# A change to a kernel

A Trainium2 kernel in raw Bass. Each change is traced through the code before it is run; then its result is given, and at the end why.

## The inputs

The reference program's inputs, by name, type and shape:

~~~text
L0_attn_x: float32 [2, 4096, 256]
L0_attn_sin: float32 [1024, 16]
L0_attn_cos: float32 [1024, 16]
L0_attn_decay: float32 [16, 2, 1]
L0_attn_Wq: float32 [256, 256]
L0_attn_Wv: float32 [256, 256]
L0_attn_Wo: float32 [256, 256]
L0_attn_Wg: float32 [256, 256]
L0_attn_ln_g: float32 [256]
L0_attn_ln_b: float32 [256]
L0_ffn_gate_W: float32 [256, 8]
L0_ffn_W1: float32 [8, 256, 512]
L0_ffn_b1: float32 [8, 512]
L0_ffn_W2: float32 [8, 512, 256]
L0_ffn_b2: float32 [8, 256]
~~~

## The kernel

This version passes the check below. Parts that the changes do not touch are left out, as marked.

~~~python
from contextlib import ExitStack
import concourse.bass as bass
from concourse import mybir
F32 = mybir.dt.float32
F16 = mybir.dt.float16
U32 = mybir.dt.uint32
I32 = mybir.dt.int32
ALU = mybir.AluOpType
ACT = mybir.ActivationFunctionType
AX_X = mybir.AxisListType.X
P = 128
D = 256
DC = D // P
E = 8
HID = 512
HC = HID // P
TOKENS = 8192
BLK = 512
NB = TOKENS // BLK
BLOCKS_PER_SEQ = 8
S = BLK // P
TILE = 256
TS = TILE // P
REGION = TOKENS + TILE
TILES = (2 * TOKENS + E * (TILE - 1)) // TILE
ROW = 528
ROWF = ROW // 2
META = 2 * D // 2
NO_TOKEN = 20000.0
WSCALE = 64.0
LN_EPS = 1e-05
W_Q, W_V, W_G, W_O = range(4)
def wait(eng, sem, value, beside=None):
    if not isinstance(value, int) or value > 0:
        if beside is not None and not isinstance(value, int):
            eng.wait_ge(*beside)
        eng.wait_ge(sem, value)
def build_attend(nc, io, keep):
# ... lines 39 to 41 left out
    with ExitStack() as ctx:
        def sb(name, shape, dt):
            return ctx.enter_context(nc.sbuf_tensor(name, shape, dt))
        def sem(name):
            return ctx.enter_context(nc.semaphore(name))
        ident = sb("ident", [P, P], F32)
        tri_ones = sb("tri_ones", [P, 2, P], F16)
        count_acc = sb("count_acc", [P, E], F16)
# ... lines 50 to 75 left out
        row = [sb(f"row_{u}", [P, S, ROWF], F32) for u in range(2)]
        x1_new = [sb(f"x1_new_{u}", [P, S * D], F32) for u in range(2)]
        x1T = sb("x1T", [P, DC * BLK], F32)
        wf32 = sb("wf32", [P, DC * HID], F32)
        bn_y = sb("bn_y", [P, S, 6], F32)
# ... lines 81 to 95 left out
        ps_a = ctx.enter_context(nc.psum_tensor("ps_a", [P, 3 * BLK], F32))
        ps_b = ctx.enter_context(nc.psum_tensor("ps_b", [P, 3 * BLK], F32))
        ps_t = ctx.enter_context(nc.psum_tensor("ps_t", [P, 2 * BLK], F32))
        vqg = [ps_a, ps_b]
        ps_n = ps_t[:, 0:E]
        yT = ps_a[:, 0:2 * BLK]
        ps_logits = ps_a[:, 2 * BLK:2 * BLK + S * E]
# ... lines 103 to 115 left out
        projected = sem("projected")
        silu_done = sem("silu_done")
        scanned = sem("scanned")
        y_done = sem("y_done")
        carried = sem("carried")
        y_by_token = sem("y_by_token")
# ... lines 122 to 135 left out
        out_projected = sem("out_projected")
        residual = sem("residual")
        x1_done = sem("x1_done")
        row_hi = sem("row_hi")
        row_lo = sem("row_lo")
        x1_by_channel = sem("x1_by_channel")
        x1T_done = sem("x1T_done")
        routed = sem("routed")
        top_done = sem("top_done")
        top_kept = sem("top_kept")
        index_done = sem("index_done")
        chosen_done = sem("chosen_done")
        onehot_done = sem("onehot_done")
        mask_done = sem("mask_done")
        summed = sem("summed")
        counted = sem("counted")
        pos_done = sem("pos_done")
        pos_read = sem("pos_read")
        picked_done = sem("picked_done")
        slots_done = sem("slots_done")
        meta_done = sem("meta_done")
        token_next = sem("token_next")
        wf_scaled = sem("wf_scaled")
        wf_hi_done = sem("wf_hi_done")
        wf_lo_done = sem("wf_lo_done")
        slots_of = sb("slots_of", [P, E], F32)
        tiles_i = sb("tiles_i", [P, E], I32)
        tiles_of = sb("tiles_of", [P, E], F32)
        tiles_to = sb("tiles_to", [P, E], F32)
        skip_rows = sb("skip_rows", [P, E], F32)
        tail_f = sb("tail_f", [P, E], F32)
        tail_i = sb("tail_i", [P, E], I32)
        NT = NB * S
        at = TS * ROWF
        blank = gate[0][:, 0:at].rearrange("p (s w) -> p s w", s=TS)
        offset_f = gate[0][:, at:at + TILES]
        total = gate[0][:, at + TILES:at + TILES + NT]
        inv = gate[0][:, at + TILES + NT:at + TILES + 2 * NT]
        behind = gate[1][:, 0:TILES * E].rearrange("p (t e) -> p t e", e=E)
        prob = gate[1][:, TILES * E:TILES * E + 2 * NT].rearrange("p (t k) -> p t k", k=2)
        skipped = yn[:, 0:TILES * E].rearrange("p (t e) -> p t e", e=E)
        dif = x1T[:, 0:NT * E].rearrange("p (t e) -> p t e", e=E)
        total_slots = sem("total_slots")
        tail_done = sem("tail_done")
        table_step = sem("table_step")
        blanked = sem("blanked")
        dif_done = sem("dif_done")
        exp_done = sem("exp_done")
        N_PAR = 12
        def pipeline(eng, step):
            for i in range(4):
                step(i // 2, i % 2, True, i >= 1, i >= 2, i >= 3)
            with eng.Fori(2, NB // 2 - 1) as j:
                for u in range(2):
                    step(j, u, True, True, True, True)
            for u in range(2):
                step(NB // 2 - 1, u, True, True, True, True)
            step(NB // 2, 0, False, True, True, True)
            step(NB // 2, 1, False, False, True, True)
            step(NB // 2 + 1, 0, False, False, False, True)
        block = ctx.enter_context(nc.Block())
        @block.sync
        def _(sp):
            def keep_x1(b, u):
                sp.dma_start(x1[:, bass.ds(b * S * D, S * D)], x1_new[u][:, :]).then_inc(x1_kept[u], 16)
            def load(j, u):
                i = 2 * j + u
                wait(sp, x_hi, i - 1)
                wait(sp, x_lo, i - 1)
                sp.dma_start(xT32[u][:, :], io["xT"][i]).then_inc(xT_in[u], 16)
                if not (isinstance(i, int) and i == 0):
                    load_tokens(i - 1, 1 - u)
            def load_tokens(b, u):
                wait(sp, x1_done, b - 1)
                sp.dma_start(x_tok[u][:, :].rearrange("p (s d) -> p s d", s=S),
                             io["x_tok"][b]).then_inc(xtok_in[u], 16)
                if not (isinstance(b, int) and b < 2):
                    keep_x1(b - 2, u)
            load(0, 0)
            for dst, src in ((lam[:, :], io["lam"]), (keep_state[:, :], io["keep_state"]),
                             (ln_gb[:, :, :], io["ln_gb"]), (ident[:, :], io["ident"]),
                             (tri_ones[:, :, :], io["tri_ones"]), (iota_e[:, :], io["iota_e"]),
                             (region_base[:, :], io["region_base"]), (token0[:, :], io["token0"]),
                             (gate_w[:, :, :], io["gate_w"]), (tile_iota[:, :], io["tile_iota"]),
                             (keep["ident16"][:, :], io["ident16"]), (keep["b1"][:, :], io["b1"])):
                sp.dma_start(dst, src).then_inc(par_in, 16)
            for i in range(1, 4):
                load(i // 2, i % 2)
            with sp.Fori(2, NB // 2) as j:
                for u in range(2):
                    load(j, u)
            load_tokens(NB - 1, 1)
            for u in range(2):
                sp.wait_ge(x1_done, NB - 1 + u)
                keep_x1(NB - 2 + u, u)
            sp.wait_ge(tail_done, 1)
            for e in range(E):
                first = sp.value_load(tail_i[0:1, e:e + 1], min_val=0, max_val=E * REGION - TILE)
                sp.dma_start(region[bass.ds(first, TILE), :].rearrange("(s p) w -> p s w", p=P),
                             blank.bitcast(F16)).then_inc(blanked, 16)
            sp.dma_start(region[E * REGION:E * REGION + TILE, :].rearrange("(s p) w -> p s w", p=P),
                         blank.bitcast(F16)).then_inc(blanked, 16)
            for u in range(2):
                sp.wait_ge(x1_kept[u], 16 * NB // 2)
            sp.wait_ge(blanked, 16 * (E + 1))
        @block.tensor
        def _(pe):
            pe.wait_ge(wa_lo_done, 2)
            def project(c, parts=(0, 1, 2)):
                for n in parts:
                    w = (W_V, W_Q, W_G)[n]
                    dst = vqg[c][:, n * BLK:(n + 1) * BLK]
                    m = 0
                    for k in range(DC):
                        for a, b in ((wa_hi, xT_hi), (wa_lo, xT_hi), (wa_hi, xT_lo)):
                            last = nc.tensor.matmul(dst, a[:, w, k, c * P:(c + 1) * P], b[:, k, :],
                                                    start=(m == 0), stop=(m == 3 * DC - 1))
                            m += 1
                if 2 in parts:
                    last.then_inc(projected, 1)
            def enter(i):
                wait(pe, x_hi, i + 1)
                wait(pe, x_lo, i + 1)
                wait(pe, y_done, 2 * i - 1)
                project(1, (0,))
            enter(0)
            project(1, (1,))
            pe.wait_ge(par_in, 16 * N_PAR)
            pe.wait_ge(set_done, 1)
            def step(j, u, now, prev, prev2, prev3):
                i = 2 * j + u
                more = now and not (isinstance(i, int) and i == NB - 1)
                if now:
                    wait(pe, silu_done, 2 * i - 1)
                    project(1, (2,))
                if prev:
                    wait(pe, y_normed, i)
                    wait(pe, residual, i - 1)
                    for c in range(DC):
                        for s in range(S):
                            last = nc.tensor.transpose(
                                ps_t[:, c * BLK + s * P:c * BLK + (s + 1) * P],
                                yn[:, s * D + c * P:s * D + (c + 1) * P], ident[:, :])
                    last.then_inc(yn_by_channel, 1)
                if now:
                    wait(pe, silu_done, 2 * i)
                    project(0, (0, 1))
                if prev3:
                    wait(pe, mask_done, i - 2)
                    wait(pe, counted, i - 3)
                    for s in range(S):
                        dst = ps_pos[:, s * E:(s + 1) * E]
                        nc.tensor.matmul(dst, tri_ones[:, 0, :], mask[:, s, :], start=True, stop=False)
                        for before in range(s):
                            nc.tensor.matmul(dst, tri_ones[:, 1, :], mask[:, before, :], start=False, stop=False)
                        last = nc.tensor.matmul(dst, tri_ones[:, 1, :], count_acc[:, :], start=False, stop=True)
                    last.then_inc(pos_done, 1)
                if now:
                    if prev3:
                        wait(pe, pos_read, i - 2)
                    project(0, (2,))
                if prev:
                    wait(pe, zlo_done, 2 * i - 1)
                    for s in range(S):
                        m = 0
                        for c in range(DC):
                            for a, b in ((z_hi, wa_hi), (z_hi, wa_lo), (z_lo, wa_hi)):
                                if s == 0 and c == 1 and m == 3:
                                    wait(pe, zhi_done, 2 * i)
                                if s == 0 and c == 1 and a is z_lo:
                                    wait(pe, zlo_done, 2 * i)
                                last = nc.tensor.matmul(ps_t[:, s * D:(s + 1) * D], a[:, c, s * P:(s + 1) * P],
                                                        b[:, W_O, c, :], start=(m == 0), stop=(m == 3 * DC - 1))
                                m += 1
                    last.then_inc(out_projected, 1)
                if now:
                    wait(pe, y_done, 2 * i + 2)
                    for s in range(S):
                        for c in range(DC):
                            last = nc.tensor.transpose(yT[:, s * D + c * P:s * D + (c + 1) * P],
                                                       y[:, c, s * P:(s + 1) * P], ident[:, :])
                    last.then_inc(y_by_token, 1)
                if more:
                    enter(i + 1)
                if prev2:
                    wait(pe, x1_done, i - 1)
                    if prev:
                        wait(pe, residual, i)
                    for c in range(DC):
                        for s in range(S):
                            last = nc.tensor.transpose(
                                ps_t[:, c * BLK + s * P:c * BLK + (s + 1) * P],
                                x1_new[u][:, s * D + c * P:s * D + (c + 1) * P], ident[:, :])
                    last.then_inc(x1_by_channel, 1)
                if more:
                    project(1, (1,))
                if prev2:
                    wait(pe, x1T_done, i - 1)
                    if now:
                        wait(pe, silu_done, 2 * i + 2)
                    if not now:
                        wait(pe, pos_read, i - 2)
                    for s in range(S):
                        for c in range(DC):
                            last = nc.tensor.matmul(ps_logits[:, s * E:(s + 1) * E],
                                                    x1T[:, c * BLK + s * P:c * BLK + (s + 1) * P],
                                                    gate_w[:, c, :], start=(c == 0), stop=(c == DC - 1))
                    last.then_inc(routed, 1)
            pipeline(pe, step)
            pe.wait_ge(counted, NB)
            nc.tensor.matmul(ps_n, tri_ones[:, 1, :], count_acc[:, :], start=True,
                             stop=True).then_inc(total_slots, 1)
        @block.vector
        def _(dve):
            v = nc.vector
            v.memset(carry[:, :], 0.0)
            v.memset(count_acc[:, :], 0.0)
            v.memset(half_pow[:, :], -0.5)
            v.memset(eps[:, :], LN_EPS)
            v.memset(minus_one[:, :], -1.0)
            v.memset(blk[:, :], float(BLK))
            v.memset(ones_e[:, :], 1.0)
            for u in range(2):
                last = v.memset(row[u][:, :, :], 0.0)
            last.then_inc(set_done, 1)
            for h in range(2):
                dve.wait_ge(wa_hi_done, h + 1)
                v.scalar_tensor_tensor(out=wa_lo[:, :, h, :], in0=wa32[h], scalar=WSCALE,
                                       in1=wa_hi[:, :, h, :], op0=ALU.mult,
                                       op1=ALU.subtract).then_inc(wa_lo_done, 1)
            dve.wait_ge(par_in, 16 * N_PAR)
            def split_x(b, u):
                wait(dve, x_hi, b + 1)
                wait(dve, projected, 2 * b)
                v.tensor_tensor(xT_lo[:, :, :], xT32[u][:, :].rearrange("p (c t) -> p c t", c=DC),
                                xT_hi[:, :, :], ALU.subtract).then_inc(x_lo, 1)
            def retain(i, u, c):
                n = 1 - c
                wait(dve, projected, 2 * i + n + 1)
                wait(dve, carried, 2 * i + n - 1)
                if n == 0:
                    wait(dve, y_by_token, i)
                v.tensor_tensor_scan(y[:, c, :], lam[:, c:c + 1].broadcast_to([P, BLK]),
                                     vqg[c][:, 0:BLK], carry[:, c:c + 1], ALU.mult,
                                     ALU.add).then_inc(scanned, 1)
                wait(dve, scanned, 2 * i + n + 1)
                v.tensor_scalar(carry[:, c:c + 1], y[:, c, BLK - 1:BLK], keep_state[:, bass.ds(i + 1, 1)], None,
                                ALU.mult).then_inc(carried, 1)
                wait(dve, carried, 2 * i + n + 1)
                v.scalar_tensor_tensor(out=y[:, c, :], in0=vqg[c][:, BLK:2 * BLK],
                                       scalar=1.0 / (WSCALE * WSCALE), in1=y[:, c, :],
                                       op0=ALU.mult, op1=ALU.mult).then_inc(y_done, 1)
            split_x(0, 0)
            def step(j, u, now, prev, prev2, prev3):
                i = 2 * j + u
                b = i - 2
                if now:
                    retain(i, u, 1)
                if prev3:
                    wait(dve, pos_done, b)
                    v.tensor_tensor(position[:, :, :], ps_pos.rearrange("p (s e) -> p s e", s=S),
                                    region_base[:, :].unsqueeze(1).broadcast_to([P, S, E]),
                                    ALU.add).then_inc(pos_read, 1)
                if prev:
                    wait(dve, silu_done, 2 * i)
                    for c in range(DC):
                        half = slice(c * BLK, (c + 1) * BLK)
                        wait(dve, affine, 2 * i - 1 + c)
                        v.tensor_tensor(yn[:, half], yn[:, half], gate[1 - u][:, half], ALU.mult).then_inc(z_done, 1)
                if prev3:
# ... lines 406 to 411 left out
                    wait(dve, picked_done, b)
                    with nc.allow_low_precision("row numbers are whole and below 2^24"):
                        v.tensor_reduce(slot[1 - u][:, :, :], picked[:, :, :, :], AX_X, ALU.add).then_inc(slots_done, 1)
                if prev:
                    wait(dve, out_projected, i - 1)
                    for c in range(DC):
# ... lines 418 to 420 left out
                if now:
                    retain(i, u, 0)
                    if not (isinstance(i, int) and i == NB - 1):
                        split_x(i + 1, 1 - u)
                if prev:
                    wait(dve, out_projected, i)
                    wait(dve, xtok_in[1 - u], 16 * (j + u))
                    t = x_tok[1 - u]
                    v.scalar_tensor_tensor(out=t[:, :], in0=ps_t[:, :], scalar=1.0 / WSCALE, in1=t[:, :],
                                           op0=ALU.mult, op1=ALU.add).then_inc(residual, 1)
                if now:
                    wait(dve, rstd_y, i)
# ... lines 433 to 439 left out
                    last.then_inc(stats_y, 1)
                if prev:
                    wait(dve, rstd_x, i - 1)
                    wait(dve, residual, i)
                    for s in range(S):
                        last = v.bn_stats(bn_x[:, s, :], t[:, s * D:(s + 1) * D])
# ... lines 446 to 449 left out
                    last.then_inc(stats_x, 1)
                if prev2:
                    rowh = row[u][:, :, :].bitcast(F16)
                    def row_low(s):
                        return v.tensor_tensor(rowh[:, s, D:2 * D], x1_new[u][:, s * D:(s + 1) * D],
                                               rowh[:, s, 0:D], ALU.subtract)
                    wait(dve, routed, b + 1)
# ... lines 457 to 486 left out
            def link(ins):
                steps[0] += 1
                ins.then_inc(table_step, 1)
                dve.wait_ge(table_step, steps[0])
# ... lines 491 to 525 left out
        def _(act):
# ... lines 527 to 529 left out
            for h in range(2):
                act.wait_ge(wa_in[h], 16)
                a.activation(wa_hi[:, :, h, :], wa32[h], ACT.Copy, scale=WSCALE).then_inc(wa_hi_done, 1)
            def split_x(b, u, loads):
                wait(act, xT_in[u], 16 * loads)
                wait(act, projected, 2 * b)
                a.activation(xT_hi[:, :, :], xT32[u][:, :].rearrange("p (c t) -> p c t", c=DC),
                             ACT.Copy).then_inc(x_hi, 1)
            split_x(0, 0, 1)
            def step(j, u, now, prev, prev2, prev3):
                i = 2 * j + u
                if now:
                    wait(act, projected, 2 * i + 1)
                    wait(act, z_done, 2 * i - 2)
                    a.activation(gate[u][:, BLK:2 * BLK], ps_b[:, 2 * BLK:3 * BLK], ACT.Silu,
                                 scale=1.0 / WSCALE).then_inc(silu_done, 1)
                if prev:
                    wait(act, yn_by_channel, i)
                    wait(act, par_in, 16 * N_PAR)
                    for c in range(DC):
                        a.activation(yn[:, c * BLK:(c + 1) * BLK], ps_t[:, c * BLK:(c + 1) * BLK], ACT.Identity,
                                     scale=ln_gb[:, 0, c:c + 1], bias=ln_gb[:, 1, c:c + 1]).then_inc(affine, 1)
                    wait(act, wf_in, 16 * i)
                    a.activation(wf32[:, :], wf32[:, :], ACT.Copy, scale=WSCALE).then_inc(wf_scaled, 1)
                    wait(act, out_projected, i - 1)
                    for c in range(DC):
                        wait(act, z_done, 2 * i - 1 + c)
                        a.activation(z_hi[:, c, :], yn[:, c * BLK:(c + 1) * BLK], ACT.Copy).then_inc(zhi_done, 1)
                    wait(act, wf_scaled, i)
                    a.activation(wf16[:, bass.ds((i - 1) * 2 * DC * HID, DC * HID)], wf32[:, :],
                                 ACT.Copy).then_inc(wf_hi_done, 1)
                if now:
                    wait(act, projected, 2 * i + 2)
                    a.activation(gate[u][:, 0:BLK], ps_a[:, 2 * BLK:3 * BLK], ACT.Silu,
                                 scale=1.0 / WSCALE).then_inc(silu_done, 1)
                    if not (isinstance(i, int) and i == NB - 1):
                        split_x(i + 1, 1 - u, j + u + 1)
                if prev2:
                    wait(act, rstd_x, i - 1)
                    wait(act, x1_by_channel, i - 3)
                    wait(act, row_lo, i - 3)
                    wait(act, x1_kept[u], 16 * (j - 1))
                    for s in range(S):
                        last = a.activation(x1_new[u][:, s * D:(s + 1) * D], x_tok[u][:, s * D:(s + 1) * D],
                                            ACT.Identity, scale=rs_x[:, 1, s:s + 1], bias=rs_x[:, 2, s:s + 1])
                    last.then_inc(x1_done, 1)
                    wait(act, x1_done, i - 1)
                    wait(act, scattered[u], 128 * (j - 1))
                    wait(act, set_done, 1)
                    a.activation(row[u][:, :, :].bitcast(F16)[:, :, 0:D],
                                 x1_new[u][:, :].rearrange("p (s d) -> p s d", s=S),
                                 ACT.Copy).then_inc(row_hi, 1)
                if prev2:
                    wait(act, x1_by_channel, i - 1)
                    wait(act, routed, i - 2)
                    a.activation(x1T[:, :], ps_t[:, :], ACT.Copy).then_inc(x1T_done, 1)
                if now:
                    wait(act, wf_lo_done, i)
                    act.dma_start(wf32[:, :], io["wf"][i]).then_inc(wf_in, 16)
                    wait(act, rstd_y, i + 1)
                    wait(act, zlo_done, 2 * i)
                    for s in range(S):
                        last = a.activation(yn[:, s * D:(s + 1) * D], yT[:, s * D:(s + 1) * D], ACT.Identity,
                                            scale=rs_y[:, 1, s:s + 1], bias=rs_y[:, 2, s:s + 1])
                    last.then_inc(y_normed, 1)
            pipeline(act, step)
            act.wait_ge(dif_done, 1)
            a.activation(dif, dif, ACT.Exp).then_inc(exp_done, 1)
        @block.gpsimd
        def _(pool):
            g = nc.gpsimd
            pool.wait_ge(par_in, 16 * N_PAR)
            pool.wait_ge(set_done, 1)
            zeros_set = (set_done, 1)
            g.tensor_copy(token[:, :], token0[:, :]).then_inc(token_next, 1)
            def rstd(mv, rs, stepped, done, n):
                g.tensor_tensor(rs[:, 2, :], mv[:, :, 0], minus_one[:, :], ALU.mult)
                g.tensor_tensor(rs[:, 0, :], mv[:, :, 1], eps[:, :], ALU.add).then_inc(stepped, 1)
                wait(pool, stepped, 2 * n + 1)
                g.tensor_tensor(rs[:, 1, :], rs[:, 0, :], half_pow[:, :], ALU.pow).then_inc(stepped, 1)
                wait(pool, stepped, 2 * n + 2)
                g.tensor_tensor(rs[:, 2, :], rs[:, 2, :], rs[:, 1, :], ALU.mult).then_inc(done, 1)
            def scatter(u, k):
                for s in range(S):
                    g.indirect_dma_start(region, bass.IndirectOffsetOnAxis(slot[u][:, k, s:s + 1], 0),
                                         row[u][:, s, :].bitcast(F16), None).then_inc(scattered[u], 16)
            def step(j, u, now, prev, prev2, prev3):
                i = 2 * j + u
                b = i - 2
                if prev3:
                    wait(pool, meta_done, b)
                    g.tensor_tensor(token[:, :], token[:, :], blk[:, :], ALU.add).then_inc(token_next, 1)
                    wait(pool, slots_done, b, beside=zeros_set)
                    wait(pool, row_lo, b, beside=zeros_set)
                    scatter(1 - u, 0)
                if prev:
                    wait(pool, wf_hi_done, i)
                    base = (i - 1) * 2 * DC * HID
                    g.tensor_tensor(wf16[:, bass.ds(base + DC * HID, DC * HID)], wf32[:, :],
                                    wf16[:, bass.ds(base, DC * HID)], ALU.subtract).then_inc(wf_lo_done, 1)
                if now:
                    wait(pool, stats_y, i + 1)
                    wait(pool, y_normed, i)
                    rstd(mv_y, rs_y, rstd_y_step, rstd_y, i)
                if prev3:
                    scatter(1 - u, 1)
                if prev:
                    wait(pool, stats_x, i)
                    wait(pool, x1_done, i - 1)
                    rstd(mv_x, rs_x, rstd_x_step, rstd_x, i - 1)
                if prev2:
                    wait(pool, chosen_done, b + 1, beside=zeros_set)
                    g.tensor_copy(m8[:, bass.ds(b * S * E, S * E)],
                                  m8_new[:, :, :].rearrange("p s e -> p (s e)")).then_inc(top_kept, 1)
                    wait(pool, row_hi, b + 1, beside=zeros_set)
                    wait(pool, token_next, b + 1, beside=zeros_set)
                    g.tensor_copy(row[u][:, :, META], token[:, :])
                    g.tensor_copy(row[u][:, :, META + 1], chosen[:, 1, :]).then_inc(meta_done, 1)
            pipeline(pool, step)
            for u in range(2):
                pool.wait_ge(scattered[u], 128 * NB // 2)
def build_experts(nc, io, keep):
# ... lines 652 to 654 left out
    WE = 4 * DC * HID
    with ExitStack() as ctx:
        def sb(name, shape, dt):
            return ctx.enter_context(nc.sbuf_tensor(name, shape, dt))
        def psum(name, shape, dt):
            return ctx.enter_context(nc.psum_tensor(name, shape, dt))
        def sem(name):
            return ctx.enter_context(nc.semaphore(name))
# ... lines 663 to 676 left out
        b2_in = sem("b2_in")
        rows_in = [sem("rows_in_0"), sem("rows_in_1")]
        scattered = [sem("y_scattered_0"), sem("y_scattered_1")]
        x_transposed = sem("x_transposed")
# ... lines 681 to 690 left out
        def pipeline(eng, step):
            for t in range(4):
                step(t // 2, t % 2, True, True)
            with eng.Fori(2, TILES // 2) as j:
                for u in range(2):
                    step(j, u, True, True)
            step(TILES // 2, 0, True, False)
            step(TILES // 2, 1, False, False)
# ... lines 699 to 701 left out
        def _(sp):
            def load(j, u):
                t = 2 * j + u
                wait(sp, x_transposed, t - 1)
                wait(sp, second_done, t - 1)
                first = sp.value_load(offset_i[0:1, bass.ds(t, 1)], min_val=0, max_val=E * REGION)
                sp.dma_start(rows[u][:, :, :].bitcast(F16),
                             region[bass.ds(first, TILE), :].rearrange("(s p) w -> p s w", p=P)
                             ).then_inc(rows_in[u], 16)
            for t in range(4):
                load(t // 2, t % 2)
            with sp.Fori(2, TILES // 2) as j:
                for u in range(2):
                    load(j, u)
            load(TILES // 2, 0)
        @block.tensor
        def _(pe):
            def transpose_rows(t, u, loads):
                wait(pe, rows_in[u], 16 * loads)
                wait(pe, x_copied, t)
                src = rows[u][:, :, :].bitcast(F16)
                for half in range(2):
                    for k in range(DC):
                        for s in range(TS):
                            at = (half * DC + k) * TILE + s * P
                            last = nc.tensor.transpose(ps_x[:, at:at + P],
                                                       src[:, s, half * D + k * P:half * D + (k + 1) * P],
                                                       ident16[:, :])
                last.then_inc(x_transposed, 1)
            transpose_rows(0, 0, 1)
            def step(j, u, now, after):
                t = 2 * j + u
                if now:
                    e = pe.value_load(expert_i[0:1, bass.ds(t, 1)], min_val=0, max_val=E - 1)
                    wait(pe, x_copied, t + 1)
                    wait(pe, relu_done, 2 * (t - 1))
                    for c in range(HC):
                        m = 0
                        for k in range(DC):
                            for wl, xl in ((0, 0), (1, 0), (0, 1)):
                                last = nc.tensor.matmul(
                                    ps_h[u][:, c * TILE:(c + 1) * TILE],
                                    wf16[:, bass.ds(e * WE + (wl * DC + k) * HID + c * P, P)],
                                    xT[u][:, (xl * DC + k) * TILE:(xl * DC + k + 1) * TILE],
                                    start=(m == 0), stop=(m == 3 * DC - 1))
                                m += 1
                        if c % 2:
                            last.then_inc(hidden, 1)
                if after:
                    transpose_rows(t + 1, 1 - u, j + u + 1)
                if not (isinstance(t, int) and t == 0):
                    e = pe.value_load(expert_i[0:1, bass.ds(t - 1, 1)], min_val=0, max_val=E - 1)
                    wait(pe, h_lo_done, t)
                    wait(pe, y_ready, t - 2)
                    for s in range(TS):
                        m = 0
                        for k in range(HC):
                            for hl, wl in ((h_hi, 0), (h_lo, 0), (h_hi, 1)):
                                last = nc.tensor.matmul(
                                    ps_y[1 - u][:, s * D:(s + 1) * D],
                                    hl[1 - u][:, k * TILE + s * P:k * TILE + (s + 1) * P],
                                    wf16[:, bass.ds(e * WE + 2 * DC * HID + (wl * HC + k) * D, D)],
                                    start=(m == 0), stop=(m == 3 * HC - 1))
                                m += 1
                    last.then_inc(projected, 1)
            pipeline(pe, step)
        @block.vector
        def _(dve):
            v = nc.vector
            def take_x(t, u):
                wait(dve, x_transposed, t + 1)
                wait(dve, hidden, 2 * (t - 1))
                v.tensor_copy(xT[u][:, :], ps_x[:, :]).then_inc(x_copied, 1)
            take_x(0, 0)
            def step(j, u, now, after):
                t = 2 * j + u
                if now:
                    wait(dve, rows_in[u], 16 * (j + 1))
                    wait(dve, dest_f_done, t - 1)
                    v.tensor_copy(token[u][:, :], rows[u][:, :, META])
                    v.tensor_scalar(is_second[u][:, :], rows[u][:, :, META + 1], expert_f[:, bass.ds(t, 1)],
                                    float(TOKENS), ALU.is_equal, ALU.mult).then_inc(second_done, 1)
                if after:
                    take_x(t + 1, 1 - u)
                if now:
                    wait(dve, h_hi_done, t + 1)
                    wait(dve, projected, t - 1)
                    v.tensor_tensor(h_lo[u][:, :], h[u][:, :], h_hi[u][:, :], ALU.subtract).then_inc(h_lo_done, 1)
                if not (isinstance(t, int) and t == 0):
                    if isinstance(t, int) and t == 1:
                        dve.wait_ge(b2_in, 16)
                    e = dve.value_load(expert_i[0:1, bass.ds(t - 1, 1)], min_val=0, max_val=E - 1)
                    wait(dve, projected, t)
                    if not (isinstance(t, int) and t < 3):
                        wait(dve, scattered[1 - u], 32 * (j + u - 1))
                    v.scalar_tensor_tensor(out=y_out[1 - u][:, :].rearrange("p (s d) -> p s d", s=TS),
                                           in0=ps_y[1 - u][:, :].rearrange("p (s d) -> p s d", s=TS),
                                           scalar=1.0 / WSCALE,
                                           in1=b2[:, bass.ds(e * D, D)].unsqueeze(1).broadcast_to([P, TS, D]),
                                           op0=ALU.mult, op1=ALU.add).then_inc(y_ready, 1)
            pipeline(dve, step)
        @block.scalar
        def _(act):
            a = nc.scalar
            act.dma_start(b2[:, :], io["b2"].partition_broadcast(P)).then_inc(b2_in, 16)
            def step(j, u, now, after):
                t = 2 * j + u
                if not now:
                    return
                e = act.value_load(expert_i[0:1, bass.ds(t, 1)], min_val=0, max_val=E - 1)
                wait(act, h_lo_done, t - 1)
                for c in range(HC):
                    if c % 2 == 0:
                        wait(act, hidden, 2 * t + c // 2 + 1)
                    last = a.activation(h[u][:, c * TILE:(c + 1) * TILE], ps_h[u][:, c * TILE:(c + 1) * TILE],
                                        ACT.Relu, scale=1.0 / WSCALE, bias=b1[:, bass.ds(e * HC + c, 1)])
                    if c % 2:
                        last.then_inc(relu_done, 1)
                wait(act, relu_done, 2 * t + 2)
                wait(act, projected, t - 1)
                a.activation(h_hi[u][:, :], h[u][:, :], ACT.Copy).then_inc(h_hi_done, 1)
            pipeline(act, step)
        @block.gpsimd
        def _(pool):
            pool.wait_ge(b2_in, 16)
            b2_set = (b2_in, 16)
            def step(j, u, now, after):
                t = 2 * j + u
                if isinstance(t, int) and t == 0:
                    return
                wait(pool, second_done, t)
                if not (isinstance(t, int) and t < 3):
                    wait(pool, scattered[1 - u], 32 * (j + u - 1))
                nc.gpsimd.tensor_tensor(dest_f[:, :], is_second[1 - u][:, :], token[1 - u][:, :],
                                        ALU.add).then_inc(dest_f_done, 1)
                wait(pool, dest_f_done, t, beside=b2_set)
                nc.gpsimd.tensor_copy(dest[1 - u][:, :], dest_f[:, :]).then_inc(dest_done, 1)
                wait(pool, dest_done, t, beside=b2_set)
                wait(pool, y_ready, t, beside=b2_set)
                for s in range(TS):
                    nc.gpsimd.indirect_dma_start(outputs, bass.IndirectOffsetOnAxis(dest[1 - u][:, s:s + 1], 0),
                                                 y_out[1 - u][:, s * D:(s + 1) * D], None,
                                                 bounds_check=2 * TOKENS - 1,
                                                 oob_is_err=False).then_inc(scattered[1 - u], 16)
            pipeline(pool, step)
            pool.wait_ge(scattered[0], 32 * (TILES // 2 + 1))
            pool.wait_ge(scattered[1], 32 * (TILES // 2))
def build_combine(nc, io, keep):
    x1, cw = keep["x1"], keep["cw"]
    y2 = io["outputs"].rearrange("(k b s p) d -> k b p s d", k=2, b=NB, p=P)
    out = io["out"].rearrange("(b s p) d -> b p s d", b=NB, p=P)
    BUFS = 4
    with ExitStack() as ctx:
        def sb(name, shape, dt):
            return ctx.enter_context(nc.sbuf_tensor(name, shape, dt))
        def sem(name):
            return ctx.enter_context(nc.semaphore(name))
        first = [sb(f"first_{u}", [P, S, D], F32) for u in range(BUFS)]
        second = [sb(f"second_{u}", [P, S, D], F32) for u in range(BUFS)]
        both = [sb(f"both_{u}", [P, S, D], F32) for u in range(BUFS)]
# ... lines 862 to 879 left out
        def pipeline(eng, step):
            for u in range(BUFS):
                step(0, u, True, u >= 1, u >= 2)
            with eng.Fori(1, NB // BUFS) as j:
                for u in range(BUFS):
                    step(j, u, True, True, True)
            step(NB // BUFS, 0, False, True, True)
            step(NB // BUFS, 1, False, False, True)
        block = ctx.enter_context(nc.Block())
        @block.sync
        def _(sp):
            def step(j, u, now, prev, prev2):
                if now:
                    wait(sp, added, BUFS * (j - 1) + u + 1)
                    sp.dma_start(first[u][:, :, :], y2[0, j * BUFS + u]).then_inc(first_in[u], 16)
                    wait(sp, summed, BUFS * (j - 1) + u + 1)
                    sp.dma_start(second[u][:, :, :], y2[1, j * BUFS + u]).then_inc(second_in[u], 16)
            pipeline(sp, step)
        @block.vector
        def _(dve):
            v = nc.vector
            v.memset(eps[:, :], LN_EPS / 4)
            v.memset(minus_one[:, :], -1.0)
            v.memset(half_pow[:, :], -0.5).then_inc(set_done, 1)
            def step(j, u, now, prev, prev2):
                i = BUFS * j + u
                w = u % 2
                if now:
                    wait(dve, rstd, i - 2)
                    wait(dve, first_in[u], 16 * (j + 1))
                    wait(dve, stored[u], 16 * j)
                    for s in range(S):
                        last = v.scalar_tensor_tensor(out=both[u][:, s, :], in0=first[u][:, s, :],
                                                      scalar=cw[:, bass.ds((i * S + s) * 2, 1)],
                                                      in1=x1[:, bass.ds((i * S + s) * D, D)],
                                                      op0=ALU.mult, op1=ALU.add)
                    last.then_inc(added, 1)
                if prev:
                    if not now:
                        wait(dve, rstd, i - 2)
                    wait(dve, bn_done, i, beside=(set_done, 1))
                    for s in range(S):
                        last = v.bn_aggr(mv[1 - w][:, s, :], bn[1 - w][:, s, :])
                    last.then_inc(stats, 1)
                if now:
                    wait(dve, added, i + 1)
                    wait(dve, weighted, i + 1)
                    v.tensor_tensor(both[u][:, :, :], both[u][:, :, :], second[u][:, :, :],
                                    ALU.add).then_inc(summed, 1)
                    wait(dve, summed, i + 1)
                    for s in range(S):
                        last = v.bn_stats(bn[w][:, s, :], both[u][:, s, :])
                    last.then_inc(bn_done, 1)
            pipeline(dve, step)
        @block.gpsimd
        def _(pool):
            g = nc.gpsimd
            pool.wait_ge(set_done, 1)
            def step(j, u, now, prev, prev2):
                i = BUFS * j + u
                if prev:
                    w = (u + 1) % 2
                    wait(pool, stats, i)
                    wait(pool, norm_done, i - 2)
                    g.tensor_tensor(rs[w][:, 2, :], mv[w][:, :, 0], minus_one[:, :], ALU.mult)
                    g.tensor_tensor(rs[w][:, 0, :], mv[w][:, :, 1], eps[:, :], ALU.add).then_inc(rstd_step, 1)
                    wait(pool, rstd_step, 2 * i - 1)
                    g.tensor_tensor(rs[w][:, 1, :], rs[w][:, 0, :], half_pow[:, :], ALU.pow).then_inc(rstd_step, 1)
                    wait(pool, rstd_step, 2 * i)
                    g.tensor_tensor(rs[w][:, 2, :], rs[w][:, 2, :], rs[w][:, 1, :], ALU.mult).then_inc(rstd, 1)
            pipeline(pool, step)
        @block.scalar
        def _(act):
            a = nc.scalar
            def step(j, u, now, prev, prev2):
                i = BUFS * j + u
                if now:
                    wait(act, second_in[u], 16 * (j + 1))
                    for s in range(S):
                        last = a.activation(second[u][:, s, :], second[u][:, s, :], ACT.Copy,
                                            scale=cw[:, bass.ds((i * S + s) * 2 + 1, 1)])
                    last.then_inc(weighted, 1)
                if prev2:
                    w, u2 = u % 2, (u + 2) % BUFS
                    wait(act, rstd, i - 1)
                    for s in range(S):
                        last = a.activation(both[u2][:, s, :], both[u2][:, s, :], ACT.Identity,
                                            scale=rs[w][:, 1, s:s + 1], bias=rs[w][:, 2, s:s + 1])
                    last.then_inc(norm_done, 1)
                    wait(act, norm_done, i - 1)
                    act.dma_start(out[i - 2], both[u2][:, :, :]).then_inc(stored[u2], 16)
            pipeline(act, step)
            for u in range(BUFS):
                act.wait_ge(stored[u], 16 * NB // BUFS)
def build(nc, io):
    io["region"] = nc.dram_tensor("region", [E * REGION + TILE, ROW], F16, kind="Internal").ap()
    io["outputs"] = nc.dram_tensor("outputs", [2 * TOKENS, D], F32, kind="Internal").ap()
    with ExitStack() as ctx:
        keep = {
            "x1": ctx.enter_context(nc.sbuf_tensor("x1", [P, NB * S * D], F32)),
            "wf16": ctx.enter_context(nc.sbuf_tensor("wf16", [P, E * 4 * DC * HID], F16)),
            "m8": ctx.enter_context(nc.sbuf_tensor("m8", [P, NB * S * E], F32)),
            "expert_f": ctx.enter_context(nc.sbuf_tensor("expert_f", [P, TILES], F32)),
            "expert_i": ctx.enter_context(nc.sbuf_tensor("expert_i", [P, TILES], I32)),
            "offset_i": ctx.enter_context(nc.sbuf_tensor("offset_i", [P, TILES], I32)),
            "ident16": ctx.enter_context(nc.sbuf_tensor("ident16", [P, P], F16)),
            "b1": ctx.enter_context(nc.sbuf_tensor("b1", [P, E * HC], F32)),
# ... lines 987 to 991 left out
def kernel(**inputs):
# ... lines 993 to 996 left out
    arrays = {
# ... lines 998 to 1007 left out
        "lam": np.repeat(inputs["L0_attn_decay"][:, 1, 0], D // 16).reshape(DC, P).T,
        "ident": np.eye(P, dtype=np.float32),
        "ident16": np.eye(P, dtype=np.float16),
        "tri_ones": np.stack([np.triu(np.ones((P, P), np.float16), 1), np.ones((P, P), np.float16)], axis=1),
        "iota_e": np.tile(np.arange(E, dtype=np.float32), (P, 1)),
        "region_base": np.tile(np.arange(E, dtype=np.float32) * REGION, (P, 1)),
        "tile_iota": np.tile(np.arange(TILES, dtype=np.float32), (P, 1)),
        "token0": (np.arange(P)[:, None] + P * np.arange(S)[None, :]).astype(np.float32),
        "keep_state": np.tile((np.arange(NB + 1) % BLOCKS_PER_SEQ != 0).astype(np.float32), (P, 1)),
# ... lines 1017 to 1019 left out
    io = {n: nc.dram_tensor(n + "_in", a.shape, mybir.dt.from_np(a.dtype), kind="ExternalInput").ap()
          for n, a in arrays.items()}
    io["out"] = nc.dram_tensor("out", [TOKENS, D], F32, kind="ExternalOutput").ap()
    build(nc, io)
    r = run_bass_kernel_spmd(nc, [{n + "_in": a for n, a in arrays.items()}], core_ids=[0])
    return r.results[0]["out"].reshape(inputs["L0_attn_x"].shape)
~~~

## The check

Each version is built for the chip and then run in the instruction-level simulator with its race detector on. The run must end, and the outputs must be finite and agree with the reference within bounds. A version can fail by a data race, a semaphore race, a deadlock, NaN or inf, wrong values, a read of memory that it has not written, or a refusal by the build. The simulator fills memory that was never written with NaN and refuses most reads of bytes that still belong to an earlier tile.

## Change 1, to the kernel above

~~~diff
--- before.py
+++ after.py
@@ -193,6 +193,8 @@
             step(NB // 2, 0, False, True, True, True)
             step(NB // 2, 1, False, False, True, True)
             step(NB // 2 + 1, 0, False, False, False, True)
+        def x1_by(now):
+            return ps_t if now else ps_b
         block = ctx.enter_context(nc.Block())
         @block.sync
         def _(sp):
@@ -262,6 +264,20 @@
             project(1, (1,))
             pe.wait_ge(par_in, 16 * N_PAR)
             pe.wait_ge(set_done, 1)
+            def transpose_x1(i, u, now):
+                wait(pe, x1_done, i - 1)
+                if now:
+                    wait(pe, residual, i)
+                else:
+                    wait(pe, y_done, 2 * NB)
+                    wait(pe, silu_done, 2 * NB)
+                    wait(pe, x1T_done, i - 2)
+                for c in range(DC):
+                    for s in range(S):
+                        last = nc.tensor.transpose(
+                            x1_by(now)[:, c * BLK + s * P:c * BLK + (s + 1) * P],
+                            x1_new[u][:, s * D + c * P:s * D + (c + 1) * P], ident[:, :])
+                last.then_inc(x1_by_channel, 1)
             def step(j, u, now, prev, prev2, prev3):
                 i = 2 * j + u
                 more = now and not (isinstance(i, int) and i == NB - 1)
@@ -280,6 +296,8 @@
                 if now:
                     wait(pe, silu_done, 2 * i)
                     project(0, (0, 1))
+                if prev2 and not prev:
+                    transpose_x1(i, u, now)
                 if prev3:
                     wait(pe, mask_done, i - 2)
                     wait(pe, counted, i - 3)
@@ -317,16 +335,8 @@
                     last.then_inc(y_by_token, 1)
                 if more:
                     enter(i + 1)
-                if prev2:
-                    wait(pe, x1_done, i - 1)
-                    if prev:
-                        wait(pe, residual, i)
-                    for c in range(DC):
-                        for s in range(S):
-                            last = nc.tensor.transpose(
-                                ps_t[:, c * BLK + s * P:c * BLK + (s + 1) * P],
-                                x1_new[u][:, s * D + c * P:s * D + (c + 1) * P], ident[:, :])
-                    last.then_inc(x1_by_channel, 1)
+                if prev2 and prev:
+                    transpose_x1(i, u, now)
                 if more:
                     project(1, (1,))
                 if prev2:
@@ -582,7 +592,7 @@
                 if prev2:
                     wait(act, x1_by_channel, i - 1)
                     wait(act, routed, i - 2)
-                    a.activation(x1T[:, :], ps_t[:, :], ACT.Copy).then_inc(x1T_done, 1)
+                    a.activation(x1T[:, :], x1_by(now)[:, 0:2 * BLK], ACT.Copy).then_inc(x1T_done, 1)
                 if now:
                     wait(act, wf_lo_done, i)
                     act.dma_start(wf32[:, :], io["wf"][i]).then_inc(wf_in, 16)
@@ -803,6 +813,7 @@
         @block.scalar
         def _(act):
             a = nc.scalar
+            act.wait_ge(rows_in[1], 16)
             act.dma_start(b2[:, :], io["b2"].partition_broadcast(P)).then_inc(b2_in, 16)
             def step(j, u, now, after):
                 t = 2 * j + u
~~~

### Trace

1. The diff, in order.
 - A helper `x1_by(now)` returns `ps_t` when `now`, else `ps_b`.
 - PE gains `transpose_x1(i, u, now)`. It touches `x1_new[u]`, `ps_t` or banks 0 and 1 of `ps_b`, and the semaphores `x1_done`, `residual`, `y_done`, `silu_done`, `x1T_done`, `x1_by_channel`.
 - A call under `prev2 and not prev`, ahead of the `ps_pos` matmuls.
 - The old inline block becomes a call under `prev2 and prev`.
 - ACT's copy into `x1T` reads `x1_by(now)[:, 0:2 * BLK]`.
 - In `build_experts`, ACT waits `rows_in[1]` at 16 before the `b2` load.

2. Which steps use which branch. The pipeline gives i=0..15 `now` True, with `prev` True from i=1 and `prev2` from i=2. Then i=16 has flags (False, True, True, True), i=17 (False, False, True, True), i=18 only `prev3`. For i=2, for a loop trip such as j=4, u=1 (i=9), and for i=15, the call waits `x1_done` i-1 and `residual` i and writes `ps_t`, in the old place. So only i=16 and i=17 change, and only i=17 moves. ACT's step receives the same flags, so both engines choose the same tensor in every step.

3. Shape and operand legality. `ps_b` is `[P, 3 * BLK]` fp32: 1536 columns, banks 0, 1, 2. Each transpose writes 128 columns at c*512+s*128, so the highest range is 896 to 1024, in banks 0 and 1, and none crosses a bank. ACT's read 0:1024 matches `x1T`'s 1024 columns. The Trainium skill's PSUM page lets ScalarE read PSUM and TensorE write it. fp32 in and out is unchanged.

4. Is `ps_b` free at i=16? Its last PE writes are `project(1, ...)` for block 15. Its readers are `retain(15, 1, 1)` on DVE (scan, then the multiply that increments `y_done`) and the Silu on `ps_b[:, 2 * BLK:3 * BLK]`. `y_done` rises twice per block, so 32 is its final value and includes the 31st, which is the c=1 multiply. The scan is closed earlier by DVE's own wait on `scanned`. `silu_done` also ends at 32, covering the 31st. Both waits stand in the `else` branch, so no reader of block 15 overlaps the write or shares a bank with it.

5. Could `ps_pos` live in `ps_b`? Its definition is in left-out lines. The printed waits point to bank 2 of `ps_a`: `pos_read` is waited before `project(0, (2,))` and before the logits, both of which write that bank, and not before `project(1, ...)`. The new writes use banks 0 and 1 of `ps_b` only.

6. Reuse between i=16 and i=17. At i=16 PE increments `x1_by_channel` to 15; ACT waits 15, copies from `ps_b`, and raises `x1T_done` to 15. At i=17 PE waits `x1T_done` at i-2 = 15 before overwriting. That is the exact count, since step 2 produced the first. ACT at i=17 waits `x1_by_channel` 16, then `routed` 15, before overwriting `x1T`; PE raises `routed` to 15 after the logits of step 16.

7. Does moving the i=17 transposes ahead of `ps_pos` close a cycle? PE now needs `x1_done` 16 before it can give `pos_done` 15.
 - `x1_done` 16 comes from ACT step 17, which needs `rstd_x` 16, `x1_by_channel` 14, `row_lo` 14 and `x1_kept[1]` 112.
 - `rstd_x` 16 comes from Pool step 16, from `stats_x` 16 and `x1_done` 15, after its scatter waits `slots_done` 14 and `row_lo` 14.
 - `stats_x` 16 comes from DVE step 16, from `out_projected` 16, which PE raises earlier in step 16. DVE waits for `pos_done` 15 only at step 17.
 - `x1_kept[1]` 112 is seven stores, blocks 1 to 13; the last is issued by `load_tokens(15, 1)`, which needs `x1_done` 14.
 None of these needs `pos_done` 15. ACT must also get past step 16's `x1T` copy: `x1_by_channel` 15 and `routed` 14, both earlier on PE. Its `row_hi` at step 16 needs `scattered[0]` 896, seven blocks up to 12, scattered in Pool step 15. The chain ends; no cycle.

8. Two of the later waits of PE step 17: `mask_done` 15 comes from DVE step 16 after `routed` 15; `pos_read` 15 comes from DVE step 17 after `pos_done` 15, which precedes the logits on PE. These counts still resolve.

9. The removed wait `residual` 16 at i=16. It guarded DVE's read of `ps_t` against the transposes, which now go elsewhere, in other banks. Does anything later write `ps_t`? Only the final `ps_n` matmul. PE before that has waited `pos_read` 15, incremented by DVE in step 17, and DVE in step 16 executes `wait(dve, residual, i)` with i=16 before `bn_stats`. So the residual read is complete and ordered before `ps_n` through that chain. ACT's last `x1T` read of `ps_t` is step 15's, before `y_normed` 16, which PE waits at step 16.

10. The experts wait: can it hang? SP's `load(0, 1)` has wait values 0 for `x_transposed` and `second_done`, which `wait` skips. So loads 0 and 1 are issued with nothing from ACT. The `b2` load follows, and Pool's initial `b2_in` wait and DVE's at t=1 are met.

11. Can another increment meet that wait? The next on `rows_in[1]` is t=3's load, which waits `second_done` 2. DVE raises that in step 1, after step 0's `wait(dve, h_hi_done, t + 1)` with value 1. ACT raises `h_hi_done` to 1 in its step 0, after the new wait in program order. The DMA page warns that two in-flight DMAs on one semaphore can fill each other's count; here the second is issued only after ACT has passed 16. The increment is ordered after the wait.

12. Weighing. No step found an unordered access, a blocked wait or an uninitialised read. The riskiest new access is the i=17 transposes overwriting `ps_b` while ACT might still be copying block 14's from it; `wait(pe, x1T_done, i - 2)` closes it at 15. The next riskiest, the early `rows_in[1]` wait, is closed by `second_done` through `h_hi_done`. The forecast is a pass, with the left-out lines as the remaining doubt.

Verdict before the run: it passes the check (chance of passing: 90 in 100).

### Result

The version passed the check.

## Why change 1 passed

A near version deadlocked:

~~~text
DeadlockException: Deadlock detected!
simulate(): machine quiescent with 9 timeline(s) still parked — deadlock:
  Core 0: ACT waits for DVE, DVE waits for PE, PE waits for ACT.
  The program has branches, so an instruction said to be still to come may never run.
  Core 0: ACT is stuck at I-2486 (Activation, kernel.py:567): z_done (Sem134) is 30 and must be >= 31. DVE I-1948 (TensorTensor, kernel.py:414) would add 1, but comes 2 instructions after I-1945, where DVE is stuck; 1 more instruction would add to it.
[cut]
~~~

From that version to this one:

~~~diff
--- before.py
+++ after.py
@@ -297,5 +297,5 @@
                     wait(pe, silu_done, 2 * i)
                     project(0, (0, 1))
-                if prev2 and not now:
+                if prev2 and not prev:
                     transpose_x1(i, u, now)
                 if prev3:
@@ -336,5 +336,5 @@
                 if more:
                     enter(i + 1)
-                if prev2 and now:
+                if prev2 and prev:
                     transpose_x1(i, u, now)
                 if more:
~~~

The place that could most easily break is the early call to `transpose_x1`, which stands ahead of the `ps_pos` matmuls that increment `pos_done`. The line that keeps it right is `if prev2 and not prev:`, which lets only i=17 take the early place.

With the near version's `if prev2 and not now:`, i=16 goes early as well. PE then waits `x1_done` 15 before it can raise `pos_done` to 14. ACT raises `x1_done` to 15 in its step 16, but that step has `prev` True, so it first runs `wait(act, z_done, 2 * i - 1 + c)`, which asks for 31. DVE raises `z_done` to 31 only after its own step 16 has passed `wait(dve, pos_done, b)` with b=14. The message shows ACT's link, `z_done` 30 with 31 needed. DVE's I-1945, two instructions before the multiply I-1948, is likely the `position` addition. PE's parked wait is not printed, but the code gives `x1_done`.

At i=17 `prev` is False, so ACT skips the `z_done` waits. Its `x1_done` 16 rests on `rstd_x` 16, which DVE and Pool reach in their steps 16 with only `pos_done` 14. PE raised that in its own step 16, so the cycle is absent. The deciding rule, that each engine runs its stream in order and stops at a wait, comes from the code and the message.

On a chip. No chip run of this version is shown, and a pass in the simulator leaves that open.

The trace in hindsight. The forecast was right. Step 7 decided it: it asked whether moving the i=17 transposes ahead of `pos_done` 15 closes a cycle, and followed `x1_done` 16 back to `rstd_x` 16, `stats_x` 16 and `out_projected` 16. The recounts agree, `x1_kept[1]` 112 and `scattered[0]` 896 included. 

Step 12 ranked the reuse of `ps_b` and the `rows_in[1]` wait as the riskiest; the near run shows that the order against `pos_done` was the tighter one. Step 5 inferred the place of `ps_pos` from waits, and step 8's `mask_done` increment stands in left-out lines. The pass bears on both doubts for the simulator: no data race and no deadlock were reported.

To carry over. When work in a software pipeline is moved ahead of an increment in the drain steps, take each drain step with its own flags and follow every wait of the moved block back through the other engines to see whether any needs that later increment. Here, among the steps with `prev2` set, `not now` and `not prev` differ only at i=16, and that step decides between a pass and a deadlock.
